# Attention scores on stacked high/low float32r operands, with q and k staged through a DRAM table

A Trainium2 kernel in raw Bass, reviewed for correctness before it was run.

## The reference

~~~python
import numpy as np
import jax
import jax.numpy as jnp
def _softmax(x, axis=-1):
    return jax.nn.softmax(x, axis=axis)
def _gelu(x):
    return jax.nn.gelu(x, approximate=True)
def _silu(x):
    return jax.nn.silu(x)
def _sigmoid(x):
    return jax.nn.sigmoid(x)
def _layernorm(x, axis=-1, eps=1e-05):
    m = jnp.mean(x, axis=axis, keepdims=True)
    v = jnp.var(x, axis=axis, keepdims=True)
    return (x - m) / jnp.sqrt(v + eps)
def _scatter_add(tgt, idx, src, axis=0):
    return tgt.at[idx].add(src)
def _segment_sum(src, seg, n):
    return jax.ops.segment_sum(src, seg, n)
kernel_name = 'mk_xattn_ffn_d1_seqx_r4_da2e3f'
def setup_inputs(seed: int=0):
    np.random.seed(seed)
    _w = jnp.asarray
    def _rec_inputs():
        import jax
        import jax.numpy as jnp
        _rk = jax.random.key(seed)
        x = 7.22e-05 + 1 * jax.random.normal(jax.random.fold_in(_rk, 1), (4, 512, 256), jnp.float32)
        _lenS = 512 - jax.random.randint(jax.random.fold_in(_rk, 7), (4,), 0, max(1, 512 // 4) + 1, jnp.int32)
        _lenS2 = 512 - jax.random.randint(jax.random.fold_in(_rk, 8), (4,), 0, max(1, 512 // 4) + 1, jnp.int32)
        _ctx_1024P = jax.random.normal(jax.random.fold_in(_rk, 11), (4, 16, 256), jnp.float32)
        _ctx_1024c = jax.random.dirichlet(jax.random.fold_in(_rk, 511), 0.3 * jnp.ones((16,), jnp.float32), (4, 512))
        _ctx_1024t = jnp.einsum('bsk,bkd->bsd', _ctx_1024c, _ctx_1024P)
        _ctx_1024t = _ctx_1024t * jax.lax.rsqrt(jnp.mean(jnp.square(_ctx_1024t)) + 1e-12) * 0.953939
        ctx_1024 = 4.13588e-05 + 0.999923 * (_ctx_1024t + 0.3 * jax.random.normal(jax.random.fold_in(_rk, 611), (4, 512, 256), jnp.float32))
        return (x, ctx_1024)
    x, ctx_1024 = _rec_inputs()
    def _L0_xattn_setup():
        import jax, jax.numpy as jnp
        import numpy as np
        B, N, E, H = (2, 1024, 256, 16)
        D = E // H
        SEG_LENS = (256, 512)
        DIL_RATES = (1, 2)
        def _dilated_attention(q, k, v, seg_lens, dil_rates):
            b, n, h, d = q.shape
            G = len(seg_lens)
            g = h // G
            scale = float(d) ** (-0.5)
            outs = []
            for i, (s, r) in enumerate(zip(seg_lens, dil_rates)):
                off = i % r
                hs = slice(i * g, (i + 1) * g)
                def _seg(x):
                    return x[:, :, hs, :].reshape(b, n // s, s, g, d)[:, :, off::r]
                qi, ki, vi = (_seg(q), _seg(k), _seg(v))
                scores = jnp.einsum('bnqhd,bnkhd->bnhqk', qi, ki) * scale
                attn = jax.nn.softmax(scores, axis=-1)
                x = jnp.einsum('bnhqk,bnkhd->bnqhd', attn, vi)
                og = jnp.zeros((b, n // s, s, g, d), q.dtype).at[:, :, off::r].set(x)
                outs.append(og.reshape(b, n, g, d))
            return jnp.concatenate(outs, axis=2)
        key = jax.random.key(seed)
        ks = jax.random.split(key, 8)
        w = lambda k, i, o: jax.random.normal(k, (i, o), jnp.float32) * (2.0 / (i + o)) ** 0.5
        return {'query': jax.random.normal(ks[0], (B, N, E), jnp.float32), 'key': jax.random.normal(ks[1], (B, N, E), jnp.float32), 'value': jax.random.normal(ks[2], (B, N, E), jnp.float32), 'Wq': w(ks[3], E, E), 'bq': jnp.zeros((E,), jnp.float32), 'Wk': w(ks[4], E, E), 'bk': jnp.zeros((E,), jnp.float32), 'Wv': w(ks[5], E, E), 'bv': jnp.zeros((E,), jnp.float32), 'Wg': w(ks[6], E, E), 'bg': jnp.zeros((E,), jnp.float32), 'Wo': w(ks[7], E, E), 'bo': jnp.zeros((E,), jnp.float32)}
    _L0_xattn_all = _L0_xattn_setup()
    _L0_xattn_in = {k: v for k, v in _L0_xattn_all.items() if k in ('Wq', 'bq', 'Wk', 'bk', 'Wv', 'bv', 'Wg', 'bg', 'Wo', 'bo')}
    del _L0_xattn_all
    def _L0_ffn_setup():
        import jax, jax.numpy as jnp
        import numpy as np
        TOP_K = 2
        def _swiglu_mlp(x, wgu, wd, inter):
            gu = x @ wgu
            a = jax.nn.silu(gu[:, :inter]) * gu[:, inter:]
            return a @ wd
        key = jax.random.key(seed)
        ks = jax.random.split(key, 6)
        H, I, E = (256, 704, 8)
        B, S = (2, 256)
        w = 0.02
        return {'x': jax.random.normal(ks[0], (B, S, H), jnp.float32), 'gate_w': jax.random.normal(ks[1], (H, E), jnp.float32) * w, 'base_wgu': jax.random.normal(ks[2], (H, 2 * I), jnp.float32) * w, 'base_wd': jax.random.normal(ks[3], (I, H), jnp.float32) * w, 'exp_wgu': jax.random.normal(ks[4], (E, H, 2 * I), jnp.float32) * w, 'exp_wd': jax.random.normal(ks[5], (E, I, H), jnp.float32) * w}
    _L0_ffn_all = _L0_ffn_setup()
    _L0_ffn_in = {k: v for k, v in _L0_ffn_all.items() if k in ('gate_w', 'base_wgu', 'base_wd', 'exp_wgu', 'exp_wd')}
    del _L0_ffn_all
    return {'x': x, 'ctx_1024': ctx_1024, 'L0_xattn_Wq': _L0_xattn_in['Wq'], 'L0_xattn_bq': _L0_xattn_in['bq'], 'L0_xattn_Wk': _L0_xattn_in['Wk'], 'L0_xattn_bk': _L0_xattn_in['bk'], 'L0_xattn_Wv': _L0_xattn_in['Wv'], 'L0_xattn_bv': _L0_xattn_in['bv'], 'L0_xattn_Wg': _L0_xattn_in['Wg'], 'L0_xattn_bg': _L0_xattn_in['bg'], 'L0_xattn_Wo': _L0_xattn_in['Wo'], 'L0_xattn_bo': _L0_xattn_in['bo'], 'L0_ffn_gate_w': _L0_ffn_in['gate_w'], 'L0_ffn_base_wgu': _L0_ffn_in['base_wgu'], 'L0_ffn_base_wd': _L0_ffn_in['base_wd'], 'L0_ffn_exp_wgu': _L0_ffn_in['exp_wgu'], 'L0_ffn_exp_wd': _L0_ffn_in['exp_wd']}
def reference(x, ctx_1024, L0_xattn_Wq, L0_xattn_bq, L0_xattn_Wk, L0_xattn_bk, L0_xattn_Wv, L0_xattn_bv, L0_xattn_Wg, L0_xattn_bg, L0_xattn_Wo, L0_xattn_bo, L0_ffn_gate_w, L0_ffn_base_wgu, L0_ffn_base_wd, L0_ffn_exp_wgu, L0_ffn_exp_wd):
    import jax
    import jax.numpy as jnp
    def _L0_xattn_ref(query, key, value, Wq, bq, Wk, bk, Wv, bv, Wg, bg, Wo, bo):
        import jax, jax.numpy as jnp
        import numpy as np
        B, N, E, H = (2, 1024, 256, 16)
        D = E // H
        SEG_LENS = (256, 512)
        DIL_RATES = (1, 2)
        def _dilated_attention(q, k, v, seg_lens, dil_rates):
            b, n, h, d = q.shape
            G = len(seg_lens)
            g = h // G
            scale = float(d) ** (-0.5)
            outs = []
            for i, (s, r) in enumerate(zip(seg_lens, dil_rates)):
                off = i % r
                hs = slice(i * g, (i + 1) * g)
                def _seg(x):
                    return x[:, :, hs, :].reshape(b, n // s, s, g, d)[:, :, off::r]
                qi, ki, vi = (_seg(q), _seg(k), _seg(v))
                scores = jnp.einsum('bnqhd,bnkhd->bnhqk', qi, ki) * scale
                attn = jax.nn.softmax(scores, axis=-1)
                x = jnp.einsum('bnhqk,bnkhd->bnqhd', attn, vi)
                og = jnp.zeros((b, n // s, s, g, d), q.dtype).at[:, :, off::r].set(x)
                outs.append(og.reshape(b, n, g, d))
            return jnp.concatenate(outs, axis=2)
        b, n, _ = query.shape
        q = query @ Wq + bq
        k = key @ Wk + bk
        v = value @ Wv + bv
        q = q.reshape(b, n, H, D)
        k = k.reshape(b, n, H, D)
        v = v.reshape(b, n, H, D)
        attn_out = _dilated_attention(q, k, v, SEG_LENS, DIL_RATES)
        attn_out = attn_out.reshape(b, n, E)
        gate = jax.nn.sigmoid(query @ Wg + bg)
        attn_out = gate * attn_out
        return attn_out @ Wo + bo
    def _L0_ffn_ref(x, gate_w, base_wgu, base_wd, exp_wgu, exp_wd):
        import jax, jax.numpy as jnp
        import numpy as np
        TOP_K = 2
        def _swiglu_mlp(x, wgu, wd, inter):
            gu = x @ wgu
            a = jax.nn.silu(gu[:, :inter]) * gu[:, inter:]
            return a @ wd
        orig_shape = x.shape
        H = orig_shape[-1]
        I = base_wd.shape[0]
        E = gate_w.shape[1]
        xt = x.reshape(-1, H)
        T = xt.shape[0]
        base_y = _swiglu_mlp(xt, base_wgu, base_wd, I)
        logits = xt @ gate_w
        probs = jax.nn.softmax(logits.astype(jnp.float32), axis=-1)
        topw, topi = jax.lax.top_k(probs, TOP_K)
        topw = topw / jnp.sum(topw, axis=-1, keepdims=True)
        topw = topw.astype(x.dtype)
        cw = jnp.zeros((T, E), x.dtype).at[jnp.arange(T)[:, None], topi].add(topw)
        out = base_y
        for e in range(E):
            ye = _swiglu_mlp(xt, exp_wgu[e], exp_wd[e], I)
            out = out + cw[:, e:e + 1] * ye
        return out.reshape(orig_shape)
    x = x + _L0_xattn_ref(_layernorm(x, axis=-1), ctx_1024, ctx_1024, L0_xattn_Wq, L0_xattn_bq, L0_xattn_Wk, L0_xattn_bk, L0_xattn_Wv, L0_xattn_bv, L0_xattn_Wg, L0_xattn_bg, L0_xattn_Wo, L0_xattn_bo)
    x = x + _L0_ffn_ref(_layernorm(x, axis=-1), L0_ffn_gate_w, L0_ffn_base_wgu, L0_ffn_base_wd, L0_ffn_exp_wgu, L0_ffn_exp_wd)
    return x
_drawn_inputs = setup_inputs
def setup_inputs(seed=0):
    import zlib
    import numpy as np
    out = dict(_drawn_inputs(seed))
    spreads = {'L0_xattn_bq': (0.0, 0.721),
     'L0_xattn_bk': (0.0, 0.8),
     'L0_xattn_bv': (0.0, 0.1),
     'L0_xattn_bg': (0.0, 0.8),
     'L0_xattn_bo': (0.0, 0.1)}
    factors = {'L0_ffn_gate_w': 3.384, 'L0_ffn_exp_wgu': 2.928, 'L0_ffn_exp_wd': 2.931}
    for name, (base, spread) in spreads.items():
        noise = np.random.default_rng([zlib.crc32(name.encode()), seed]).standard_normal(out[name].shape)
        drawn = base * np.exp(spread * noise) if base else spread * noise
        out[name] = jnp.asarray(drawn.astype(out[name].dtype))
    for name, factor in factors.items():
        out[name] = (out[name] * factor).astype(out[name].dtype)
    return out
~~~

## The kernel before

This version passed the check below.

Parts that the change does not touch are left out, as marked.

~~~python
from contextlib import ExitStack
import concourse.bass as bass
from concourse import mybir
F32 = mybir.dt.float32
F32R = mybir.dt.float32r
I32 = mybir.dt.int32
ALU = mybir.AluOpType
ACT = mybir.ActivationFunctionType
X = mybir.AxisListType.X
ds = bass.ds
P = 128
BATCH, NTOK, D = 4, 512, 256
T = BATCH * NTOK
KD = D // P
HEADS, HDIM = 16, 16
GH = HEADS // 2
SEG = 256
NSEG = T // SEG
UNITS = NSEG + BATCH
PAIRS = GH // 2
LN_EPS = 1e-5
F = 704
FB = 6
FSZ = [P] * (F // P) + [F % P]
E = 8
TOPK = 2
JOBS = T * TOPK // SEG + E - 1
COLS = 2 * (JOBS + 1)
ROWS = T + SEG
BIG = 3.0e38
def build(nc, x, ctx_in, Wq, bq, Wk, bk, Wv, bv, Wg, bg, Wo, bo, gate_w, base_wgu, base_wd,
          exp_wgu, exp_wd, out):
    xn_tab = nc.dram_tensor("xn_tab", (ROWS, D), F32, kind="Internal").ap()
    x_seg = x.rearrange("b (s p a) d -> (b s) p (a d)", p=P, a=2)
    ctx_seg = ctx_in.rearrange("b (s p a) d -> (b s) p (a d)", p=P, a=2)
    out_seg = out[0:T, :].rearrange("(s p a) d -> s p (a d)", p=P, a=2)
    xn_seg = xn_tab[0:T, :].rearrange("(s p a) d -> s p (a d)", p=P, a=2)
    es = ExitStack()
    with es:
        def sb(name, shape, dt=F32, where=None):
            return (where or es).enter_context(nc.sbuf_tensor(name, shape, dt))
        def ps(name, shape=(P, 512), where=None):
            return (where or es).enter_context(nc.psum_tensor(name, list(shape), F32))
        starts = []
        def sem(name, start=0):
            made = es.enter_context(nc.semaphore(name))
# ... lines 47 to 66 left out
        gT = sb("gT", [P, UNITS * SEG])
        attn = sb("attn", [P, UNITS * SEG])
        xn = [sb(f"xn{h}", [P, 2, D]) for h in range(2)]
        stats = [sb(f"stats{h}", [P, 2, 6]) for h in range(2)]
        mv = [sb(f"mv{h}", [P, 2, 2]) for h in range(2)]
        veps = [sb(f"veps{h}", [P, 2]) for h in range(2)]
        rstd = [sb(f"rstd{h}", [P, 2]) for h in range(2)]
        raw_gu0 = sb("raw_gu0", [P, KD, 2 * F])
        raw_d0 = sb("raw_d0", [P, FB, D])
        logits = sb("logits", [P, 2 * NSEG, E])
        early = ExitStack()
        ctx_s = [sb(f"ctx_s{h}", [P, 2 * D], where=early) for h in range(2)]
        xT = [sb(f"xT{h}", [P, KD, SEG], where=early) for h in range(2)]
        cT = [sb(f"cT{h}", [P, KD, SEG], where=early) for h in range(2)]
        qT = sb("qT", [P, UNITS * SEG], where=early)
        kT = sb("kT", [P, UNITS * SEG], where=early)
        v_all = sb("v_all", [P, UNITS * 2, P], where=early)
        km = [sb(f"km{r}", [P, 2, SEG], where=early) for r in range(PAIRS)]
        qs = [sb(f"qs{h}", [P, SEG], where=early) for h in range(2)]
        vpad = [sb(f"vpad{h}", [P, 2, GH, P], where=early) for h in range(2)]
        prob = [sb(f"prob{r}", [P, 2, 2, SEG], where=early) for r in range(2)]
        pT = [[sb(f"pT{r}{h}", [P, 2, SEG], where=early) for h in range(2)] for r in range(2)]
        nmax = [sb(f"nmax{r}", [P, 2, 2], where=early) for r in range(2)]
        rsum = [sb(f"rsum{h}", [P, 2, GH], where=early) for h in range(2)]
        rinv = [sb(f"rinv{h}", [P, 2, GH], where=early) for h in range(2)]
        rexp = [sb(f"rexp{h}", [P, 2, GH, HDIM], where=early) for h in range(2)]
        rts = [sb(f"rts{h}", [P, SEG], where=early) for h in range(2)]
        early.close()
        ag = [sb(f"ag{h}", [P, 3 * P]) for h in range(2)]
        x2T = [sb(f"x2T{h}", [P, KD, SEG]) for h in range(2)]
        shared = ExitStack()
        x2h = sb("x2h", [P, NSEG, KD, SEG], F32R, where=shared)
        x2l = sb("x2l", [P, NSEG, KD, SEG], F32R, where=shared)
        shared.close()
# ... lines 101 to 117 left out
        NT = 2 * NSEG
# ... lines 119 to 155 left out
        passed = sem("passed")
        consts = sem("consts")
        dv = sem("dv")
        gp = sem("gp")
        var_rdy = sem("var_rdy")
        rstd_rdy = sem("rstd_rdy")
        xn_rdy = sem("xn_rdy")
        xt_ps = sem("xt_ps", 2)
        ct_ps = sem("ct_ps", 2)
        xt_ev = sem("xt_ev", 1)
        ct_ev = sem("ct_ev", 1)
        q_ps, k_ps, g_ps1, v_ps = sem("q_ps"), sem("k_ps"), sem("g_ps1"), sem("v_ps", 2)
        q_ev, k_ev, ge_ev, v_ev = sem("q_ev", 1), sem("k_ev", 1), sem("ge_ev", 1), sem("v_ev", 1)
        bm_rdy = sem("bm_rdy")
        qs_rdy, vp_rdy, km_rdy = sem("qs_rdy"), sem("vp_rdy"), sem("km_rdy")
        s_ps = sem("s_ps", 9)
        m_rdy = sem("m_rdy")
        p_rdy = sem("p_rdy", 4)
        t_ps = sem("t_ps", 3)
        pt_ev = [sem(f"pt_ev{h}", 1) for h in range(2)]
        pv_ps = sem("pv_ps", 2)
        o_ev = sem("o_ev", 1)
        rt_ps = sem("rt_ps", 2)
        rexp_rdy, rts_rdy = sem("rexp_rdy"), sem("rts_rdy", 1)
# ... lines 180 to 211 left out
        block = es.enter_context(nc.Block())
        def alone(eng):
            eng.sem_inc(passed, 1)
        def view(t, *shape):
# ... lines 216 to 222 left out
        WEIGHT_LOADS = 14
        HOT = 8
        HOT0 = NSEG - 1 - TOPK * 2 * NSEG // HOT
        def raw_loads(h, n, size=16):
            return size * n + (size if h == 0 else 0)
        @block.sync
        def _(sp):
            def load_ctx(s, h):
                sp.dma_start(ctx_s[h][:, :], ctx_seg[s]).then_inc(ld_c[h], 16)
            for h in range(2):
                sp.dma_start(x_all[:, h, :], x_seg[h]).then_inc(ld_x[h], 16)
                load_ctx(h, h)
            sp.wait_ge(ld_w, 16 * WEIGHT_LOADS)
            sp.dma_start(x_all[:, 2:NSEG, :], x_seg[2:NSEG].rearrange("s p d -> p s d")).then_inc(ld_x2, 16)
            for made, start in starts:
                if start:
                    sp.sem_inc(made, start)
            with sp.Fori(1, NSEG // 2) as i:
                for h in range(2):
                    sp.wait_ge(ld_c[h], 16 * i)
                    alone(sp)
                    sp.wait_ge(ct_ps, at(ct_ps, 2 * i + (h - 1)))
                    load_ctx(2 * i + h, h)
            def load_gu(h, w):
                sp.dma_start(raw_gu[h][:, :, :], w.rearrange("(k p) f -> p k f", p=P)).then_inc(ld_gu[h], 16)
            def load_d(h, w):
                sp.dma_start(raw_d[h][:, 0:FB - 1, :],
                             w[0:(FB - 1) * P, :].rearrange("(k p) n -> p k n", p=P)).then_inc(ld_d[h], 16)
                sp.dma_start(raw_d[h][0:FSZ[-1], FB - 1, :], w[(FB - 1) * P:F, :]).then_inc(ld_d[h], 16)
            load_gu(0, base_wgu)
            load_d(0, base_wd)
            with sp.Fori(0, NSEG // 2) as i:
                for h in range(2):
                    sp.wait_ge(xn2_rdy, 2 * i + (h + 1))
                    alone(sp)
                    sp.wait_ge(xn2_st[h], at(xn2_st[h], 16 * i))
                    sp.dma_start(xn_seg[2 * i + h], xn[h][:, :, :].rearrange("p a d -> p (a d)")).then_inc(xn2_st[h], 16)
            sp.wait_ge(consts, 2)
            sp.dma_start(xn_tab[T:ROWS, :].rearrange("(a p) d -> p a d", a=2), zero[:, :, :]).then_inc(zero_st, 16)
            sp.dma_start(out[T:ROWS, :].rearrange("(a p) d -> p a d", a=2), zero[:, :, :]).then_inc(zero_st, 16)
            def expert_of(j):
                return ds(sp.value_load(jobi[0:1, ds(j, 1)], min_val=0, max_val=E - 1), 1)
            def expert_gu(j, h):
                sp.wait_ge(wl_rdy, FB * j)
                alone(sp)
                load_gu(h, exp_wgu[expert_of(j), :, :].rearrange("u k f -> (u k) f"))
            def expert_d(j, h):
# ... lines 270 to 309 left out
        def _(pool):
# ... lines 311 to 316 left out
            step(pool.affine_select(out=ident[:, :], in_=ident[:, :], compare_op=ALU.not_equal, fill=1.0,
                                    base=0, pattern=[[-1, P]], channel_multiplier=1))
            step(pool.memset(headmask[:, :], 1.0))
            step(pool.affine_select(out=headmask[:, :], in_=headmask[:, :], compare_op=ALU.is_ge, fill=0.0,
                                    base=0, pattern=[[-HDIM, GH]], channel_multiplier=1))
            step(pool.affine_select(out=headmask[:, :], in_=headmask[:, :], compare_op=ALU.is_ge, fill=0.0,
                                    base=HDIM - 1, pattern=[[HDIM, GH]], channel_multiplier=-1))
            step(pool.memset(halves[:, :], -0.5))
            step(pool.memset(ones[:, :], 1.0))
            step(pool.memset(tri[:, :], 1.0))
            step(pool.affine_select(out=tri[:, :], in_=tri[:, :], compare_op=ALU.is_gt, fill=0.0,
                                    base=0, pattern=[[1, P]], channel_multiplier=-1))
            for h in range(2):
                step(pool.memset(vpad[h][:, :, :, :], 0.0))
            pool.sem_inc(consts, 1)
            def rsqrt1(s, h):
                pool.wait_ge(var_rdy, s + 1)
                pool.tensor_tensor(rstd[h][:, :], veps[h][:, :], halves[:, :], ALU.pow).then_inc(rstd_rdy, 1)
            def operands(u, h):
                cols = ds(SEG * u, SEG)
                pool.wait_ge(s_ps, at(s_ps, 8 * u - 8))
                alone(pool)
                pool.tensor_copy(qs[h][:, :], qT[:, cols]).then_inc(qs_rdy, 1)
                for hp in range(PAIRS):
                    pool.wait_ge(s_ps, at(s_ps, 8 * u + (2 * hp - 6)))
                    alone(pool)
                    pool.tensor_tensor(km[hp][:, :, :],
                                       kT[:, cols].unsqueeze(1).to_broadcast([P, 2, SEG]),
                                       headmask[:, 2 * hp:2 * hp + 2].unsqueeze(2).to_broadcast([P, 2, SEG]),
                                       ALU.mult).then_inc(km_rdy, 1)
                pool.wait_ge(rt_ps, at(rt_ps, u - 1))
                alone(pool)
                for kb in range(2):
                    diag = vpad[h][:, kb, :, :].rearrange("p g c -> p (g c)")
                    last = pool.tensor_copy(
                        bass.AP(diag.tensor, diag.offset, [list(diag.ap[0]), [P + HDIM, GH], [1, HDIM]]),
                        v_all[:, ds(2 * u + kb, 1), :].rearrange("p u (g c) -> p (u g) c", g=GH))
                last.then_inc(vp_rdy, 1)
            for h in range(2):
                rsqrt1(h, h)
            with pool.Fori(0, NSEG // 2 - 1) as i:
                for h in range(2):
                    rsqrt1(2 * i + (h + 2), h)
            pool.wait_ge(q_ev, at(q_ev, 1))
            pool.wait_ge(k_ev, at(k_ev, 1))
            pool.wait_ge(v_ev, at(v_ev, 1))
            operands(0, 0)
            pool.wait_ge(q_ev, at(q_ev, NSEG))
            pool.wait_ge(k_ev, at(k_ev, NSEG))
            pool.wait_ge(v_ev, at(v_ev, NSEG))
            operands(1, 1)
            with pool.Fori(1, UNITS // 2) as i:
                for h in range(2):
                    operands(2 * i + h, h)
            pool.tensor_tensor(x_all[:, :, :].rearrange("p s (a d) -> p (s a) d", a=2),
                               x_all[:, :, :].rearrange("p s (a d) -> p (s a) d", a=2),
                               bo_b[:, :].unsqueeze(1).to_broadcast([P, 2 * NSEG, D]), ALU.add).then_inc(xbo_rdy, 1)
            pool.wait_ge(o_ev, at(o_ev, UNITS))
            def rsqrt2(s, h):
                pool.wait_ge(var2, s + 1)
                pool.tensor_tensor(rstd[h][:, :], veps[h][:, :], halves[:, :], ALU.pow).then_inc(rstd2, 1)
            def token_low2(s, h):
                pool.wait_ge(x2h_rdy, at(x2h_rdy, s + 1))
                alone(pool)
                pool.tensor_tensor(x2l[:, ds(s, 1), :, :].rearrange("p u k t -> p (u k) t"), x2T[h][:, :, :],
                                   x2h[:, ds(s, 1), :, :].rearrange("p u k t -> p (u k) t").bitcast(F32),
                                   ALU.subtract).then_inc(x2l_rdy, 1)
            def low_down(m, r, blocks=range(FB)):
                for fb in blocks:
                    sz = FSZ[fb]
                    pool.wait_ge(wd_rdy, FB * m + (fb + 1))
                    pool.tensor_tensor(wl_d[0:sz, fb, :], raw_d[r][0:sz, fb, :],
                                       wh_d[0:sz, fb, :].bitcast(F32), ALU.subtract).then_inc(wdl_rdy, 1)
            for h in range(2):
                rsqrt2(h, h)
# ... lines 392 to 410 left out
            def gather(j, h):
                pool.wait_ge(tj_ps, at(tj_ps, j))
                alone(pool)
                pool.tensor_copy(slot_g[:, :], toki[:, ds(2 * j, 2)]).then_inc(sg_cp, 1)
                pool.wait_ge(sg_cp, j + 1)
                alone(pool)
# ... lines 417 to 419 left out
            def scatter(j, h, first=False):
                if not first:
                    for a in range(2):
                        pool.wait_ge(scat[a], 16 * j)
                    alone(pool)
                pool.tensor_copy(slot_s[:, :], toki[:, ds(2 * j, 2)]).then_inc(ss_cp, 1)
                pool.wait_ge(ss_cp, at(ss_cp, j + 1))
                pool.wait_ge(y_rdy, at(y_rdy, j + (NSEG + 1)))
                alone(pool)
                for a in range(2):
                    pool.indirect_dma_start(out[:, :], bass.IndirectOffsetOnAxis(slot_s[:, a:a + 1], 0),
                                            y_s[h][:, a, :], None, compute_op=ALU.add).then_inc(scat[a], 16)
            def expert_job(j, h, n, last=False, previous="job"):
                if not last:
# ... lines 434 to 455 left out
        def _(sc):
            loads = [(w_s[:, :, :], w.rearrange("(k p) o -> p k o", p=P)) for w_s, w in
                     ((wq_s, Wq), (wk_s, Wk), (wg_s, Wg), (wv_s, Wv), (wo_s, Wo), (gw_s, gate_w))]
            for n, b in enumerate((bq, bk, bg)):
                for ob in range(2):
                    loads.append((bias_s[:, n, ob:ob + 1], b[ob * P:(ob + 1) * P].rearrange("(p u) -> p u", u=1)))
            loads += [(bv_b[:, :], bv.partition_broadcast(P)), (bo_b[:, :], bo.partition_broadcast(P))]
            for dst, src in loads:
                sc.dma_start(dst, src).then_inc(ld_w, 16)
            assert len(loads) == WEIGHT_LOADS
            sc.wait_ge(ld_w, 16 * WEIGHT_LOADS)
            sc.activation(bias_m[:, :], bias_s[:, 0, :], ACT.Copy, scale=0.25).then_inc(bm_rdy, 1)
            sc.wait_ge(bm_rdy, 1)
            def input_tile(s, h):
                sc.wait_ge(xt_ps, at(xt_ps, s + 1))
                sc.wait_ge(v_ps, at(v_ps, s - 1))
                sc.activation(xT[h][:, :, :], view(bank[0], KD, SEG), ACT.Copy).then_inc(xt_ev, 1)
            def projected(s):
                g0, g1 = ds(SEG * s, SEG), ds(T + P * s, P)
                sc.wait_ge(q_ps, s + 1)
                sc.activation(qT[:, g0], bank[2][:, 0:SEG], ACT.Identity, bias=bias_m[:, 0:1], scale=0.25)
                sc.activation(qT[:, g1], bank[2][:, SEG:SEG + P], ACT.Identity, bias=bias_m[:, 1:2],
                              scale=0.25).then_inc(q_ev, 1)
                sc.wait_ge(g_ps1, s + 1)
                sc.activation(gT[:, g0], bank[4][:, 0:SEG], ACT.Sigmoid, bias=bias_s[:, 2, 0:1])
                sc.activation(gT[:, g1], bank[4][:, SEG:SEG + P], ACT.Sigmoid,
                              bias=bias_s[:, 2, 1:2]).then_inc(ge_ev, 1)
            input_tile(0, 0)
            with sc.Fori(0, NSEG // 2 - 1) as i:
                for h in range(2):
                    input_tile(2 * i + (h + 1), 1 - h)
                    projected(2 * i + h)
            input_tile(NSEG - 1, 1)
            projected(NSEG - 2)
            projected(NSEG - 1)
            def exps(g, h, hp):
                r = g % 2 if isinstance(g, int) else hp % 2
                sc.wait_ge(t_ps, at(t_ps, 2 * g - 2))
                for qb in range(2):
                    sc.wait_ge(m_rdy, 2 * g + (qb + 1))
                    for k in range(2):
                        last = sc.activation(prob[r][:, qb, k, :], view(bank[2 * r + qb], 2, SEG)[:, k, :],
                                             ACT.Exp, bias=nmax[r][:, qb, k:k + 1],
                                             accum_out=rsum[h][:, qb, 2 * hp + k:2 * hp + k + 1])
                    last.then_inc(p_rdy, 1)
            def evacuate(g, hp):
                r = hp % 2
                sc.wait_ge(t_ps, at(t_ps, 2 * g + 2))
                sc.wait_ge(pv_ps, at(pv_ps, g - 1))
                sc.activation(pT[r][1][:, :, :], view(bank[5], 2, SEG), ACT.Copy).then_inc(pt_ev[1], 1)
            def attend(i, last_units=False):
                for c in range(2 * PAIRS):
# ... lines 508 to 512 left out
                    if c % PAIRS == PAIRS - 1:
                        h = c // PAIRS
                        sc.wait_ge(rt_ps, at(rt_ps, 2 * i + (h + 1)))
                        sc.wait_ge(o_ev, at(o_ev, 2 * i + h))
                        sc.activation(rts[h][:, :], bank[7][:, 0:SEG], ACT.Copy).then_inc(rts_rdy, 1)
            exps(0, 0, 0)
            exps(1, 0, 1)
# ... lines 520 to 523 left out
            def high_down(m, r, fb):
                sz = FSZ[fb]
                sc.activation(wh_d[0:sz, fb, :], raw_d[r][0:sz, fb, :], ACT.Copy).then_inc(wd_rdy, 1)
            def attention_tile(s, h):
                sc.wait_ge(xo_ps, at(xo_ps, s - 1))
                sc.activation(ag[h][:, 0:SEG], attn[:, ds(SEG * s, SEG)], ACT.Copy)
                sc.activation(ag[h][:, SEG:SEG + P], attn[:, ds(P * s + T, P)], ACT.Copy).then_inc(ag_rdy, 1)
            def tokens2(s, h):
                sc.wait_ge(t2_ps, at(t2_ps, s + 1))
                sc.wait_ge(lg_ps, at(lg_ps, s - 1))
                sc.wait_ge(x2l_rdy, at(x2l_rdy, s - 1))
                sc.activation(x2T[h][:, :, :], view(bank[2 + h], KD, SEG), ACT.Copy).then_inc(t2_ev, 1)
                sc.activation(x2h[:, ds(s, 1), :, :].rearrange("p u k t -> p (u k) t"),
                              view(bank[2 + h], KD, SEG), ACT.Copy).then_inc(x2h_rdy, 1)
            sc.wait_ge(gated, UNITS)
            for h in range(2):
                attention_tile(h, h)
# ... lines 541 to 554 left out
            def act_high(m, fb):
                sz = FSZ[fb]
                sc.wait_ge(a_rdy, at(a_rdy, FB * m + (fb + 1)))
                sc.wait_ge(dn_ps, at(dn_ps, FB * m + (fb - 5)))
                sc.activation(act_h[0:sz, fb, :], act[fb % 2][0:sz, :], ACT.Copy).then_inc(ah_rdy, 1)
            def token_high(j, h):
                sc.wait_ge(tj_ps, at(tj_ps, j + 1))
                sc.activation(xjh[h][:, :, :], view(bank[6], KD, SEG), ACT.Copy).then_inc(xjh_rdy, 1)
            def split_down(j, h, fb):
                sc.wait_ge(dn_ps, at(dn_ps, FB * j + (FB * (NSEG - 1) + fb + 1)))
                high_down(j + 1, h, fb)
            def weigh(j, h):
# ... lines 567 to 571 left out
                ins.then_inc(y_rdy, 1)
            def mlp(m, j=None, h=None, n=None, n_next=1, own=True, following=True, previous=True):
                for fb in range(FB):
                    silu(m, fb)
# ... lines 576 to 608 left out
        def _(pe):
            pe.wait_ge(consts, 1)
            pe.wait_ge(ld_w, 16 * WEIGHT_LOADS)
            def transposes(dst, src):
# ... lines 613 to 631 left out
            def projections(s, h):
# ... lines 633 to 636 left out
                project(s, 3, wk_s, cT[h], k_ps, k_ev)
                pe.wait_ge(v_ev, at(v_ev, s))
                for a in range(2):
                    n = P if a == 0 else D
# ... lines 641 to 643 left out
                last.then_inc(v_ps, 1)
            input_tiles(0, 0, 1)
            with pe.Fori(0, NSEG // 2 - 1) as i:
                for h in range(2):
                    input_tiles(2 * i + (h + 1), 1 - h, i + (h + 1))
                    projections(2 * i + h, h)
            input_tiles(NSEG - 1, 1, NSEG // 2)
            projections(NSEG - 2, 0)
            projections(NSEG - 1, 1)
            def scores(g, u, h, hp):
                if hp == 0:
                    pe.wait_ge(qs_rdy, u + 1)
                pe.wait_ge(km_rdy, g + 1)
                for qb in range(2):
                    pe.wait_ge(p_rdy, at(p_rdy, 2 * g + (qb - 3)))
                    pe.matmul(bank[2 * (hp % 2) + qb][:, :], qs[h][:, qb * P:(qb + 1) * P],
                              km[hp][:, :, :].rearrange("p k t -> p (k t)"), start=True, stop=True).then_inc(s_ps, 1)
            def transpose_probs(g, hp):
                pe.wait_ge(p_rdy, at(p_rdy, 2 * g + 2))
                for k in range(2):
                    pe.wait_ge(pt_ev[k], at(pt_ev[k], g))
                    for kb in range(2):
                        for qb in range(2):
                            last = pe.transpose(bank[4 + k][:, kb * SEG + qb * P:kb * SEG + (qb + 1) * P],
                                                prob[hp % 2][:, qb, k, kb * P:(kb + 1) * P], ident[:, :])
                    last.then_inc(t_ps, 1)
            def values(g, u, h, hp):
                if hp == 0:
                    pe.wait_ge(vp_rdy, u + 1)
                    pe.wait_ge(o_ev, at(o_ev, u))
                for k in range(2):
# ... lines 675 to 679 left out
                last.then_inc(pv_ps, 1)
                if hp == PAIRS - 1:
                    pe.wait_ge(rexp_rdy, u + 1)
                    pe.wait_ge(rts_rdy, at(rts_rdy, u))
                    for qb in range(2):
                        last = pe.transpose(bank[7][:, qb * P:(qb + 1) * P],
                                            rexp[h][:, qb, :, :].rearrange("p g c -> p (g c)"), ident[:, :])
                    last.then_inc(rt_ps, 1)
            def attend(i, last_units=False):
                for c in range(2 * PAIRS):
                    g = 8 * i + c
                    if not (last_units and c + 2 >= 2 * PAIRS):
                        n = c + 2
                        scores(g + 2, 2 * i + n // PAIRS, (n // PAIRS) % 2, n % PAIRS)
                    if not (last_units and c + 1 >= 2 * PAIRS):
                        transpose_probs(g + 1, (c + 1) % PAIRS)
                    values(g, 2 * i + c // PAIRS, c // PAIRS, c % PAIRS)
            for evacuated in (q_ev, k_ev, v_ev, ge_ev):
                pe.wait_ge(evacuated, at(evacuated, NSEG))
            scores(0, 0, 0, 0)
            scores(1, 0, 0, 1)
            transpose_probs(0, 0)
            with pe.Fori(0, UNITS // 2 - 1) as i:
                attend(i)
            attend(UNITS // 2 - 1, True)
            def out_project(s, h):
                pe.wait_ge(ag_rdy, s + 1)
                pe.wait_ge(x1_rdy, at(x1_rdy, s - 1))
                xo = view(bank[h], 2, D)
                even, odd, group1 = (ag[h][:, c * P:(c + 1) * P] for c in range(3))
                pe.matmul(xo[:, 0, :], even, wo_s[:, 0, :], start=True, stop=True)
                pe.matmul(xo[:, 1, :], odd, wo_s[:, 0, :], start=True, stop=False)
                pe.matmul(xo[:, 1, :], group1, wo_s[:, 1, :], start=False, stop=True).then_inc(xo_ps, 1)
            def router_logits(s, h, next_one=True):
                pe.wait_ge(xn2_rdy, s + 1)
                pe.wait_ge(x2h_rdy, at(x2h_rdy, s - 1))
# ... lines 716 to 744 left out
            def down(m, fb, h):
# ... lines 746 to 759 left out
                last.then_inc(dn_ps, 1)
            def mlp(m, h, high, low, previous=True, each=None, job=None):
                for fb in range(FB):
                    if job is not None:
# ... lines 764 to 773 left out
                    if each:
                        each(fb)
            def shared(s, h, previous=True, each=None, job=None):
                def tokens(t):
                    return lambda kd: t[:, ds(s, 1), kd, :].rearrange("p u t -> p (u t)")
                pe.wait_ge(x2l_rdy, at(x2l_rdy, s + 1))
                mlp(s, h, tokens(x2h), tokens(x2l), previous, each, job)
            def count_tokens(fb):
                if fb == 0:
                    pe.wait_ge(m_in, 1)
                    mem = member[:, :, :].rearrange("p t e -> p (t e)")
                    pe.matmul(bank[7][:, 0:P], tri[:, :], mem, start=True, stop=True)
                    pe.matmul(bank[7][:, P:2 * P], ones[:, :], mem, start=True, stop=True).then_inc(pre_ps, 1)
            slots = bank[7][:, 0:2 * COLS]
            def place_tokens(s):
                def each(fb):
                    for c in range(2 * fb - 2, 2 * fb) if 0 < fb <= HOT // 2 else ():
                        pe.wait_ge(hot_rdy, HOT * s + (c + 1 - HOT0 * HOT))
                        pe.matmul(slots, hot[c % 4][:, :], val[c % 4][:, :, :].rearrange("p v c -> p (v c)"),
                                  start=False, stop=False, skip_group_check=True).then_inc(hot_ps, 1)
                return each
            def job_tokens(j, h, n):
# ... lines 796 to 798 left out
                transposes(bank[6], xg[h]).then_inc(tj_ps, 1)
            def expert_job(j, h, n_next=None, previous=True):
                def each(fb):
                    if fb == 3 and n_next is not None:
# ... lines 803 to 812 left out
            pe.matmul(slots, ones[:, :], val[0][:, :, :].rearrange("p v c -> p (v c)"), start=True, stop=False,
                      skip_group_check=True).then_inc(hot_ps, 1)
            with pe.Fori(0, (NSEG - 1 - HOT0) // 2) as i:
                for h in range(2):
# ... lines 817 to 828 left out
        def _(ve):
# ... lines 830 to 844 left out
            def variance(src, h, done):
# ... lines 846 to 852 left out
                chained()
                ve.tensor_scalar(veps[h][:, :], mv[h][:, :, 1], LN_EPS, None, ALU.add).then_inc(done, 1)
            def normalise(src, h, done):
                for a in range(2):
                    last = ve.tensor_scalar(xn[h][:, a, :], src[:, a, :], mv[h][:, a, 0:1], rstd[h][:, a:a + 1],
                                            ALU.subtract, ALU.mult)
                last.then_inc(done, 1)
            def seg_rows(s):
                return x_all[:, ds(s, 1), :].rearrange("p u (a d) -> p (u a) d", a=2)
            def context_tile(s, h):
                ve.wait_ge(ct_ps, at(ct_ps, s + 1))
                ve.wait_ge(v_ps, at(v_ps, s - 1))
                ve.tensor_copy(cT[h][:, :, :], view(bank[1], KD, SEG)).then_inc(ct_ev, 1)
            def norm(s, h):
                ve.wait_ge(rstd_rdy, s + 1)
                ve.wait_ge(xt_ps, at(xt_ps, s - 1))
                normalise(seg_rows(s), h, xn_rdy)
            def keys(s):
                ve.wait_ge(k_ps, s + 1)
                ve.tensor_scalar(kT[:, ds(SEG * s, SEG)], bank[3][:, 0:SEG], bias_s[:, 1, 0:1], None, ALU.add)
                ve.tensor_scalar(kT[:, ds(T + P * s, P)], bank[3][:, SEG:SEG + P], bias_s[:, 1, 1:2], None,
                                 ALU.add).then_inc(k_ev, 1)
            def values_of(s):
                ve.wait_ge(v_ps, at(v_ps, s + 1))
                pv = view(bank[5], 2, D)
                ve.tensor_tensor(v_all[:, ds(2 * s, 2), :], pv[:, :, 0:P],
                                 bv_b[:, 0:P].unsqueeze(1).to_broadcast([P, 2, P]), ALU.add)
                ve.tensor_tensor(v_all[:, ds(2 * NSEG + s, 1), :].rearrange("p u f -> p (u f)"), pv[:, 1, P:D],
                                 bv_b[:, P:D], ALU.add).then_inc(v_ev, 1)
            def project_steps(s, h, ahead=2):
                if ahead >= 1:
                    context_tile(s + 1, 1 - h)
                if ahead >= 2:
                    variance(seg_rows(s + 2), h, var_rdy)
                keys(s)
                if ahead >= 2:
                    norm(s + 2, h)
                values_of(s)
            for h in range(2):
                ve.wait_ge(ld_x[h], 16)
                variance(seg_rows(h), h, var_rdy)
            for h in range(2):
                norm(h, h)
            context_tile(0, 0)
            ve.wait_ge(ld_x2, 16)
            with ve.Fori(0, NSEG // 2 - 1) as i:
                loop_of(i, 8)
                for h in range(2):
# ... lines 901 to 903 left out
            project_steps(NSEG - 1, 1, ahead=0)
            def maxima(g, hp):
                for qb in range(2):
                    ve.wait_ge(s_ps, at(s_ps, 2 * g + (qb + 1)))
                    ve.tensor_reduce(nmax[hp % 2][:, qb, :], view(bank[2 * (hp % 2) + qb], 2, SEG), X, ALU.max,
                                     negate=True).then_inc(m_rdy, 1)
            def evacuate(g, hp):
                ve.wait_ge(t_ps, at(t_ps, 2 * g + 1))
                ve.wait_ge(pv_ps, at(pv_ps, g - 1))
                ve.tensor_copy(pT[hp % 2][0][:, :, :], view(bank[4], 2, SEG)).then_inc(pt_ev[0], 1)
            def attend(i, last_units=False):
                for c in range(2 * PAIRS):
# ... lines 916 to 927 left out
                    if c % PAIRS == PAIRS - 1:
                        ve.wait_ge(rts_rdy, at(rts_rdy, u + 1))
                        ve.tensor_tensor(attn[:, ds(SEG * u, SEG)], bank[6][:, 0:SEG], rts[h][:, :],
                                         ALU.mult).then_inc(o_ev, 1)
                        ve.wait_ge(o_ev, at(o_ev, u + 1))
                        ve.tensor_tensor(attn[:, ds(SEG * u, SEG)], attn[:, ds(SEG * u, SEG)], gT[:, ds(SEG * u, SEG)],
                                         ALU.mult).then_inc(gated, 1)
            ve.wait_ge(ge_ev, at(ge_ev, NSEG))
            maxima(0, 0)
# ... lines 937 to 945 left out
            def low_up(m, r, fb):
                ve.wait_ge(wh_rdy, FB * m + (fb + 1))
                ve.tensor_tensor(gu(wl_gu, fb), gu(raw_gu[r], fb), gu(wh_gu, fb).bitcast(F32),
                                 ALU.subtract).then_inc(wl_rdy, 1)
            ve.wait_ge(o_ev, at(o_ev, UNITS))
            def residual1(s, h):
                ve.wait_ge(xo_ps, at(xo_ps, s + 1))
                ve.tensor_tensor(seg_rows(s), seg_rows(s), view(bank[h], 2, D), ALU.add).then_inc(x1_rdy, 1)
                ve.wait_ge(x1_rdy, at(x1_rdy, s + 1))
                variance(seg_rows(s), h, var2)
# ... lines 956 to 986 left out
            def route_top():
                ve.wait_ge(lg_ps, at(lg_ps, NSEG))
                step(ve.tensor_copy(logits[:, :, :], view(bank[7], 2 * NSEG, E)))
                ve.wait_ge(consts, 2)
                top(0, logits[:, :, :])
            def route_second():
                step(ve.scalar_tensor_tensor(out=l2[:, :, :], in0=sel[:, 0, :, :], scalar=-BIG, in1=logits[:, :, :],
                                             op0=ALU.mult, op1=ALU.add))
                top(1, l2[:, :, :])
                ve.tensor_tensor(wexp[:, 0, :], m1[:, 1, :], m1[:, 0, :], ALU.subtract).then_inc(dif_rdy, 1)
                ve.tensor_tensor(member[:, :, :], sel[:, 0, :, :], sel[:, 1, :, :], ALU.add).then_inc(m_in, 1)
            def route_weights():
                ve.wait_ge(ex_rdy, 1)
# ... lines 1000 to 1046 left out
            def one_hot(s, c):
# ... lines 1048 to 1052 left out
                ve.tensor_scalar(val[c % 4][:, 1, :], iota[:, 0:COLS], col_of[:, k], wt_of[:, k],
                                 ALU.is_equal, ALU.mult).then_inc(hot_rdy, 1)
            def gate(m, fb):
                sz = FSZ[fb]
# ... lines 1057 to 1060 left out
                ve.tensor_tensor(act[fb % 2][0:sz, :], sg[fb % 2][0:sz, :], bank[2 + fb % 2][0:sz, 0:SEG],
                                 ALU.mult).then_inc(a_rdy, 1)
            def act_low(m, fb):
                sz = FSZ[fb]
                ve.wait_ge(ah_rdy, at(ah_rdy, FB * m + (fb + 1)))
                ve.tensor_tensor(act_l[0:sz, fb, :], act[fb % 2][0:sz, :], act_h[0:sz, fb, :].bitcast(F32),
                                 ALU.subtract).then_inc(al_rdy, 1)
            def slot_table():
                ve.wait_ge(hot_ps, at(hot_ps, TOPK * NT + 1))
# ... lines 1070 to 1076 left out
            def residual(s, h, n):
                ve.wait_ge(dn_ps, at(dn_ps, FB * s + FB))
                ve.wait_ge(out_st[h], at(out_st[h], 16 * n - 16))
                ve.tensor_tensor(y_s[h][:, :, :], seg_rows(s), view(bank[4 + h], 2, D), ALU.add).then_inc(y_rdy, 1)
            def token_low(j, h):
                ve.wait_ge(xjh_rdy, j + 1)
                ve.tensor_tensor(xjl[h][:, :, :], view(bank[6], KD, SEG), xjh[h][:, :, :].bitcast(F32),
                                 ALU.subtract).then_inc(xjl_rdy, 1)
            def mlp(m, each=lambda fb: None, job=None, h=None, n_next=None):
                for fb in range(FB):
# ... lines 1087 to 1125 left out
_INS = ["x", "ctx_1024"] + [f"L0_xattn_{w}{g}" for g in "qkvgo" for w in ("W", "b")] + \
       ["L0_ffn_gate_w", "L0_ffn_base_wgu", "L0_ffn_base_wd", "L0_ffn_exp_wgu", "L0_ffn_exp_wd"]
def kernel(**inputs):
# ... lines 1129 to 1133 left out
    for name in _INS:
        a = np.ascontiguousarray(inputs[name])
        arrays[name] = a
        args.append(nc.dram_tensor(name, a.shape, mybir.dt.from_np(a.dtype), kind="ExternalInput").ap())
    args.append(nc.dram_tensor("out", (ROWS, D), F32, kind="ExternalOutput").ap())
# ... lines 1139 to 1142 left out
~~~

## The change

The change replaces the fp32 score matmuls by float32r ones that keep nearly fp32 accuracy. Each projected q and k segment is split into a rounded high part and a low remainder, stored to `qk_tab`, and loaded back per unit so that the four high/low products of a head pair stack along the 128 contraction rows. Zeros in `k_st` separate the two heads of a pair, so one matmul per query block still yields both heads' scores. The Pool engine no longer builds masked keys; it only makes the low parts and pads the values.

~~~diff
--- before.py
+++ after.py
@@ -30,8 +30,9 @@
 BIG = 3.0e38
 def build(nc, x, ctx_in, Wq, bq, Wk, bk, Wv, bv, Wg, bg, Wo, bo, gate_w, base_wgu, base_wd,
           exp_wgu, exp_wd, out):
     xn_tab = nc.dram_tensor("xn_tab", (ROWS, D), F32, kind="Internal").ap()
+    qk_tab = nc.dram_tensor("qk_tab", (UNITS, 4, P, SEG), F32, kind="Internal").ap()
     x_seg = x.rearrange("b (s p a) d -> (b s) p (a d)", p=P, a=2)
     ctx_seg = ctx_in.rearrange("b (s p a) d -> (b s) p (a d)", p=P, a=2)
     out_seg = out[0:T, :].rearrange("(s p a) d -> s p (a d)", p=P, a=2)
     xn_seg = xn_tab[0:T, :].rearrange("(s p a) d -> s p (a d)", p=P, a=2)
@@ -77,13 +78,13 @@
         early = ExitStack()
         ctx_s = [sb(f"ctx_s{h}", [P, 2 * D], where=early) for h in range(2)]
         xT = [sb(f"xT{h}", [P, KD, SEG], where=early) for h in range(2)]
         cT = [sb(f"cT{h}", [P, KD, SEG], where=early) for h in range(2)]
-        qT = sb("qT", [P, UNITS * SEG], where=early)
-        kT = sb("kT", [P, UNITS * SEG], where=early)
+        qk32 = [sb(f"qk32{h}", [P, 2, SEG + P], where=early) for h in range(2)]
+        qk_hl = [sb(f"qk_hl{h}", [P, 4, SEG + P], F32R, where=early) for h in range(2)]
         v_all = sb("v_all", [P, UNITS * 2, P], where=early)
-        km = [sb(f"km{r}", [P, 2, SEG], where=early) for r in range(PAIRS)]
-        qs = [sb(f"qs{h}", [P, SEG], where=early) for h in range(2)]
+        q_st = [sb(f"q_st{h}", [P, PAIRS, SEG], F32R, where=early) for h in range(2)]
+        k_st = [sb(f"k_st{h}", [P, PAIRS, 2 * SEG], F32R, where=early) for h in range(2)]
         vpad = [sb(f"vpad{h}", [P, 2, GH, P], where=early) for h in range(2)]
         prob = [sb(f"prob{r}", [P, 2, 2, SEG], where=early) for r in range(2)]
         pT = [[sb(f"pT{r}{h}", [P, 2, SEG], where=early) for h in range(2)] for r in range(2)]
         nmax = [sb(f"nmax{r}", [P, 2, 2], where=early) for r in range(2)]
@@ -166,9 +167,12 @@
         ct_ev = sem("ct_ev", 1)
         q_ps, k_ps, g_ps1, v_ps = sem("q_ps"), sem("k_ps"), sem("g_ps1"), sem("v_ps", 2)
         q_ev, k_ev, ge_ev, v_ev = sem("q_ev", 1), sem("k_ev", 1), sem("ge_ev", 1), sem("v_ev", 1)
         bm_rdy = sem("bm_rdy")
-        qs_rdy, vp_rdy, km_rdy = sem("qs_rdy"), sem("vp_rdy"), sem("km_rdy")
+        qkh_rdy, qkl_rdy = sem("qkh_rdy"), sem("qkl_rdy", 2)
+        qk_stored = [sem(f"qk_stored{h}", 1) for h in range(2)]
+        ld_unit = [sem(f"ld_unit{h}") for h in range(2)]
+        vp_rdy = sem("vp_rdy")
         s_ps = sem("s_ps", 9)
         m_rdy = sem("m_rdy")
         p_rdy = sem("p_rdy", 4)
         t_ps = sem("t_ps", 3)
@@ -228,8 +232,25 @@
         @block.sync
         def _(sp):
             def load_ctx(s, h):
                 sp.dma_start(ctx_s[h][:, :], ctx_seg[s]).then_inc(ld_c[h], 16)
+            def store_qk(i, h):
+                sp.wait_ge(qkl_rdy, at(qkl_rdy, 2 * i + (h + 1)))
+                alone(sp)
+                sp.wait_ge(qk_stored[h], at(qk_stored[h], 32 * i))
+                sp.dma_start(qk_tab[ds(2 * i + h, 1), :, :, :].rearrange("u j p t -> p (u j) t"),
+                             qk_hl[h][:, :, 0:SEG].bitcast(F32)).then_inc(qk_stored[h], 16)
+                sp.dma_start(qk_tab[ds(NSEG + i, 1), :, :, h * P:(h + 1) * P].rearrange("u j p t -> p (u j) t"),
+                             qk_hl[h][:, :, SEG:SEG + P].bitcast(F32)).then_inc(qk_stored[h], 16)
+            def load_unit(u, h):
+                tab = qk_tab[ds(u, 1), :, :, :].rearrange("u j (g r) t -> (u j) r g t", g=PAIRS)
+                for c in range(4):
+                    rows = slice(2 * HDIM * c, 2 * HDIM * (c + 1))
+                    sp.dma_start(q_st[h][rows, :, :].bitcast(F32), tab[2 * (c // 2)]).then_inc(ld_unit[h], 16)
+                    for k in range(2):
+                        rows = slice(HDIM * (2 * c + k), HDIM * (2 * c + k + 1))
+                        sp.dma_start(k_st[h][rows, :, k * SEG:(k + 1) * SEG].bitcast(F32),
+                                     tab[1 + 2 * (c % 2)][k * HDIM:(k + 1) * HDIM]).then_inc(ld_unit[h], 16)
             for h in range(2):
                 sp.dma_start(x_all[:, h, :], x_seg[h]).then_inc(ld_x[h], 16)
                 load_ctx(h, h)
             sp.wait_ge(ld_w, 16 * WEIGHT_LOADS)
@@ -242,16 +263,30 @@
                     sp.wait_ge(ld_c[h], 16 * i)
                     alone(sp)
                     sp.wait_ge(ct_ps, at(ct_ps, 2 * i + (h - 1)))
                     load_ctx(2 * i + h, h)
+                    store_qk(i - 1, h)
+            sp.wait_ge(consts, 1)
+            for h in range(2):
+                sp.wait_ge(qk_stored[h], at(qk_stored[h], 32))
+                load_unit(h, h)
+            for h in range(2):
+                store_qk(NSEG // 2 - 1, h)
             def load_gu(h, w):
                 sp.dma_start(raw_gu[h][:, :, :], w.rearrange("(k p) f -> p k f", p=P)).then_inc(ld_gu[h], 16)
             def load_d(h, w):
                 sp.dma_start(raw_d[h][:, 0:FB - 1, :],
                              w[0:(FB - 1) * P, :].rearrange("(k p) n -> p k n", p=P)).then_inc(ld_d[h], 16)
                 sp.dma_start(raw_d[h][0:FSZ[-1], FB - 1, :], w[(FB - 1) * P:F, :]).then_inc(ld_d[h], 16)
             load_gu(0, base_wgu)
             load_d(0, base_wd)
+            for h in range(2):
+                sp.wait_ge(qk_stored[h], at(qk_stored[h], 32 * (NSEG // 2)))
+            with sp.Fori(1, UNITS // 2) as i:
+                for h in range(2):
+                    sp.wait_ge(s_ps, at(s_ps, 16 * i + (8 * h - 8)))
+                    alone(sp)
+                    load_unit(2 * i + h, h)
             with sp.Fori(0, NSEG // 2) as i:
                 for h in range(2):
                     sp.wait_ge(xn2_rdy, 2 * i + (h + 1))
                     alone(sp)
@@ -326,25 +361,19 @@
             step(pool.memset(tri[:, :], 1.0))
             step(pool.affine_select(out=tri[:, :], in_=tri[:, :], compare_op=ALU.is_gt, fill=0.0,
                                     base=0, pattern=[[1, P]], channel_multiplier=-1))
             for h in range(2):
+                step(pool.memset(k_st[h][:, :, :].bitcast(F32), 0.0))
                 step(pool.memset(vpad[h][:, :, :, :], 0.0))
             pool.sem_inc(consts, 1)
             def rsqrt1(s, h):
                 pool.wait_ge(var_rdy, s + 1)
                 pool.tensor_tensor(rstd[h][:, :], veps[h][:, :], halves[:, :], ALU.pow).then_inc(rstd_rdy, 1)
-            def operands(u, h):
-                cols = ds(SEG * u, SEG)
-                pool.wait_ge(s_ps, at(s_ps, 8 * u - 8))
-                alone(pool)
-                pool.tensor_copy(qs[h][:, :], qT[:, cols]).then_inc(qs_rdy, 1)
-                for hp in range(PAIRS):
-                    pool.wait_ge(s_ps, at(s_ps, 8 * u + (2 * hp - 6)))
-                    alone(pool)
-                    pool.tensor_tensor(km[hp][:, :, :],
-                                       kT[:, cols].unsqueeze(1).to_broadcast([P, 2, SEG]),
-                                       headmask[:, 2 * hp:2 * hp + 2].unsqueeze(2).to_broadcast([P, 2, SEG]),
-                                       ALU.mult).then_inc(km_rdy, 1)
+            def qk_low(s, h):
+                pool.wait_ge(qkh_rdy, s + 1)
+                pool.tensor_tensor(qk_hl[h][:, 2:4, :], qk32[h][:, :, :], qk_hl[h][:, 0:2, :].bitcast(F32),
+                                   ALU.subtract).then_inc(qkl_rdy, 1)
+            def pad_values(u, h):
                 pool.wait_ge(rt_ps, at(rt_ps, u - 1))
                 alone(pool)
                 for kb in range(2):
                     diag = vpad[h][:, kb, :, :].rearrange("p g c -> p (g c)")
@@ -356,19 +385,15 @@
                 rsqrt1(h, h)
             with pool.Fori(0, NSEG // 2 - 1) as i:
                 for h in range(2):
                     rsqrt1(2 * i + (h + 2), h)
-            pool.wait_ge(q_ev, at(q_ev, 1))
-            pool.wait_ge(k_ev, at(k_ev, 1))
-            pool.wait_ge(v_ev, at(v_ev, 1))
-            operands(0, 0)
-            pool.wait_ge(q_ev, at(q_ev, NSEG))
-            pool.wait_ge(k_ev, at(k_ev, NSEG))
+                    qk_low(2 * i + h, h)
+            for h in range(2):
+                qk_low(NSEG - 2 + h, h)
             pool.wait_ge(v_ev, at(v_ev, NSEG))
-            operands(1, 1)
-            with pool.Fori(1, UNITS // 2) as i:
-                for h in range(2):
-                    operands(2 * i + h, h)
+            with pool.Fori(0, UNITS // 2) as i:
+                for h in range(2):
+                    pad_values(2 * i + h, h)
             pool.tensor_tensor(x_all[:, :, :].rearrange("p s (a d) -> p (s a) d", a=2),
                                x_all[:, :, :].rearrange("p s (a d) -> p (s a) d", a=2),
                                bo_b[:, :].unsqueeze(1).to_broadcast([P, 2 * NSEG, D]), ALU.add).then_inc(xbo_rdy, 1)
             pool.wait_ge(o_ev, at(o_ev, UNITS))
@@ -469,26 +494,31 @@
             def input_tile(s, h):
                 sc.wait_ge(xt_ps, at(xt_ps, s + 1))
                 sc.wait_ge(v_ps, at(v_ps, s - 1))
                 sc.activation(xT[h][:, :, :], view(bank[0], KD, SEG), ACT.Copy).then_inc(xt_ev, 1)
-            def projected(s):
+            def projected(s, h, stored):
                 g0, g1 = ds(SEG * s, SEG), ds(T + P * s, P)
                 sc.wait_ge(q_ps, s + 1)
-                sc.activation(qT[:, g0], bank[2][:, 0:SEG], ACT.Identity, bias=bias_m[:, 0:1], scale=0.25)
-                sc.activation(qT[:, g1], bank[2][:, SEG:SEG + P], ACT.Identity, bias=bias_m[:, 1:2],
+                sc.wait_ge(qkl_rdy, at(qkl_rdy, s - 1))
+                sc.activation(qk32[h][:, 0, 0:SEG], bank[2][:, 0:SEG], ACT.Identity, bias=bias_m[:, 0:1], scale=0.25)
+                sc.activation(qk32[h][:, 0, SEG:SEG + P], bank[2][:, SEG:SEG + P], ACT.Identity, bias=bias_m[:, 1:2],
                               scale=0.25).then_inc(q_ev, 1)
                 sc.wait_ge(g_ps1, s + 1)
                 sc.activation(gT[:, g0], bank[4][:, 0:SEG], ACT.Sigmoid, bias=bias_s[:, 2, 0:1])
                 sc.activation(gT[:, g1], bank[4][:, SEG:SEG + P], ACT.Sigmoid,
                               bias=bias_s[:, 2, 1:2]).then_inc(ge_ev, 1)
+                sc.wait_ge(q_ev, at(q_ev, s + 1))
+                sc.wait_ge(k_ev, at(k_ev, s + 1))
+                sc.wait_ge(qk_stored[h], at(qk_stored[h], stored))
+                sc.activation(qk_hl[h][:, 0:2, :], qk32[h][:, :, :], ACT.Copy).then_inc(qkh_rdy, 1)
             input_tile(0, 0)
             with sc.Fori(0, NSEG // 2 - 1) as i:
                 for h in range(2):
                     input_tile(2 * i + (h + 1), 1 - h)
-                    projected(2 * i + h)
+                    projected(2 * i + h, h, 32 * i)
             input_tile(NSEG - 1, 1)
-            projected(NSEG - 2)
-            projected(NSEG - 1)
+            projected(NSEG - 2, 0, 16 * (NSEG - 2))
+            projected(NSEG - 1, 1, 16 * (NSEG - 2))
             def exps(g, h, hp):
                 r = g % 2 if isinstance(g, int) else hp % 2
                 sc.wait_ge(t_ps, at(t_ps, 2 * g - 2))
                 for qb in range(2):
@@ -649,16 +679,15 @@
                     projections(2 * i + h, h)
             input_tiles(NSEG - 1, 1, NSEG // 2)
             projections(NSEG - 2, 0)
             projections(NSEG - 1, 1)
-            def scores(g, u, h, hp):
+            def scores(g, h, hp, n):
                 if hp == 0:
-                    pe.wait_ge(qs_rdy, u + 1)
-                pe.wait_ge(km_rdy, g + 1)
+                    pe.wait_ge(ld_unit[h], 16 * 12 * n)
                 for qb in range(2):
                     pe.wait_ge(p_rdy, at(p_rdy, 2 * g + (qb - 3)))
-                    pe.matmul(bank[2 * (hp % 2) + qb][:, :], qs[h][:, qb * P:(qb + 1) * P],
-                              km[hp][:, :, :].rearrange("p k t -> p (k t)"), start=True, stop=True).then_inc(s_ps, 1)
+                    pe.matmul(bank[2 * (hp % 2) + qb][:, :], q_st[h][:, hp, qb * P:(qb + 1) * P],
+                              k_st[h][:, hp, :], start=True, stop=True).then_inc(s_ps, 1)
             def transpose_probs(g, hp):
                 pe.wait_ge(p_rdy, at(p_rdy, 2 * g + 2))
                 for k in range(2):
                     pe.wait_ge(pt_ev[k], at(pt_ev[k], g))
@@ -689,16 +718,16 @@
                 for c in range(2 * PAIRS):
                     g = 8 * i + c
                     if not (last_units and c + 2 >= 2 * PAIRS):
                         n = c + 2
-                        scores(g + 2, 2 * i + n // PAIRS, (n // PAIRS) % 2, n % PAIRS)
+                        scores(g + 2, (n // PAIRS) % 2, n % PAIRS, i + n // (2 * PAIRS) + 1)
                     if not (last_units and c + 1 >= 2 * PAIRS):
                         transpose_probs(g + 1, (c + 1) % PAIRS)
                     values(g, 2 * i + c // PAIRS, c // PAIRS, c % PAIRS)
             for evacuated in (q_ev, k_ev, v_ev, ge_ev):
                 pe.wait_ge(evacuated, at(evacuated, NSEG))
-            scores(0, 0, 0, 0)
-            scores(1, 0, 0, 1)
+            scores(0, 0, 0, 1)
+            scores(1, 0, 1, 1)
             transpose_probs(0, 0)
             with pe.Fori(0, UNITS // 2 - 1) as i:
                 attend(i)
             attend(UNITS // 2 - 1, True)
@@ -866,12 +895,13 @@
             def norm(s, h):
                 ve.wait_ge(rstd_rdy, s + 1)
                 ve.wait_ge(xt_ps, at(xt_ps, s - 1))
                 normalise(seg_rows(s), h, xn_rdy)
-            def keys(s):
+            def keys(s, h):
                 ve.wait_ge(k_ps, s + 1)
-                ve.tensor_scalar(kT[:, ds(SEG * s, SEG)], bank[3][:, 0:SEG], bias_s[:, 1, 0:1], None, ALU.add)
-                ve.tensor_scalar(kT[:, ds(T + P * s, P)], bank[3][:, SEG:SEG + P], bias_s[:, 1, 1:2], None,
+                ve.wait_ge(qkl_rdy, at(qkl_rdy, s - 1))
+                ve.tensor_scalar(qk32[h][:, 1, 0:SEG], bank[3][:, 0:SEG], bias_s[:, 1, 0:1], None, ALU.add)
+                ve.tensor_scalar(qk32[h][:, 1, SEG:SEG + P], bank[3][:, SEG:SEG + P], bias_s[:, 1, 1:2], None,
                                  ALU.add).then_inc(k_ev, 1)
             def values_of(s):
                 ve.wait_ge(v_ps, at(v_ps, s + 1))
                 pv = view(bank[5], 2, D)
@@ -883,9 +913,9 @@
                 if ahead >= 1:
                     context_tile(s + 1, 1 - h)
                 if ahead >= 2:
                     variance(seg_rows(s + 2), h, var_rdy)
-                keys(s)
+                keys(s, h)
                 if ahead >= 2:
                     norm(s + 2, h)
                 values_of(s)
             for h in range(2):
~~~

## The check

The check is the build for the chip, then a run in the instruction-level simulator with its race detector on. The run must end, and the outputs must be finite and agree with the reference within bounds. The ways it can end:

A. it passes
B. a data race: two accesses to the same memory (SBUF, PSUM or DRAM) that nothing orders, a PSUM bank conflict among them
C. a semaphore race: a wait that different increments can meet, or an increment or clear that is not ordered with a wait and can change what the wait sees
D. deadlock or hang: instructions wait on each other for ever, whether the build finds the cycle, the simulator stops, or the run times out
E. NaN or inf turns up in an output or on the way
F. wrong values: finite, but they differ from the reference by more than the check allows
G. a read of memory that was never written or still holds another tile's data, or an access out of bounds
H. the build refuses the kernel: no space, an operand or instruction that the hardware rules do not allow, or a check of the builder such as low-precision accumulation
I. the chip stops the program with an error

## The review, before the run

**Layout.** `qk_hl` holds q-high, k-high, q-low and k-low at j = 0..3. In `load_unit`, `tab[2 * (c // 2)]` gives q-high, q-high, q-low, q-low, and `tab[1 + 2 * (c % 2)]` gives k-high, k-low, k-high, k-low. All four products appear. "(g r)" with g=4 makes r=32, which is two heads of 16 rows. Head k fills rows 16(2c+k) and columns k·256 onward; the rest of `k_st` is zero. Unit 8+i receives its column halves from segments 2i and 2i+1. The layout is correct.

**qk32.** ACT writes slot 0 and DVE slot 1. Both first wait `at(qkl_rdy, s - 1)`, so `qk_low(s-2)` has read the buffer, and that follows ACT's own copy. ACT then waits for q_ev and k_ev at s+1 before the copy. Safe.

**qk_hl.** ACT waits `qk_stored[h]` at 32·i, which covers both 16-count stores of every earlier segment of that parity. The tail value 16·(8−2) = 96 equals 32·3. Pool writes the low half only after `qkh_rdy`, hence after that wait. Safe.

**DRAM table.** Loads of units 0 and 1 follow 32 counts on their own parity. Later loads follow 32·4 = 128 on both, so the half-rows of units 8 to 11 are complete. Stores for h=0 and h=1 interleave 512-byte runs in one row but share no byte.

**q_st, k_st.** Pool's zeroing precedes `consts`, and SP waits `consts` ≥ 1. Each load makes 4·(1+2) = 12 DMAs, so 192 counts per unit; PE waits `16 * 12 * n`. In `attend`, n = i + (c+2)//8 + 1 is the unit's round at both places where hp is 0. Reuse waits s_ps at 16i+8h−8 = 8(u−1), which is all eight matmuls of unit u−2. PE had already waited for that unit's loads, so the DMA write-after-write is ordered too.

**Deadlock.** SP now waits for `qkl_rdy` of segment s−2 before issuing context s+1. `qk_low(s-2)` needs projections s−2, context no later than s−1, and `rsqrt1(s)`. `variance(s)` runs in `project_steps(s-2)` ahead of `keys`. `norm(s+2)` needs `rsqrt1(s+2)`, which Pool reaches after `qk_low(s-1)`; of DVE's work that needs nothing later than `keys(s-1)`, already issued. No cycle was found. Starting counts of 2 and 1 make the first-trip waits 1 or more.

**SBUF.** qT, kT, km and qs gave back 34 KiB per partition. The new tiles take 6+12+8+16 = 42 KiB. The permanent tiles plus the early group come to roughly 180 KiB, below the 208 KiB usable according to the Trainium skill (SBUF — State Buffer). The visible late tiles reuse the early region only after `gated` or `o_ev` reaches UNITS, and the new DMA reads and writes precede that through PE.

**PSUM and matmul shape.** Banks and their waits are unchanged. The output is 512 fp32 columns, one bank. Both operands are F32R.

**Pool order.** `pad_values` keeps its rt_ps wait, and v_ev at NSEG still precedes the x_all bias add.

**Numerics.** High plus low with all four products loses far less than a single rounded pass. The feed-forward part already relies on the same kind of split.

**Least trusted place.** The F32R operands are filled through F32 views: `q_st[h][rows, :, :].bitcast(F32)` by DMA, and `k_st` also by an F32 memset. Every F32R operand whose producer is visible in the earlier version was written by an engine instruction with F32R output. The bits are already rounded, since `qk_hl` was written as F32R and zero is exact. The view is also needed on the SP queue: the Trainium skill (DMA: Bandwidth & Descriptors) counts any float32r destination as a cast, which only GpSimd's queue may do. A builder that demands an F32R producer dtype would still refuse this; nothing shown establishes such a rule.

Chances: A 70%, B 5%, C 2%, D 3%, E 1%, F 4%, G 1%, H 13%, I 1%.

Forecast: A

## The result

The version passed the check.

## Why

The change moves q and k through two-slot rings and a DRAM table. It holds because every reuse waits on a count that the true reader produces. The pass shows that build, race detector and comparison accept it; the reasons below come from counting in the code.

**Projection ring.** ACT writes slot 0 of `qk32[h]` and DVE slot 1, both after `qkl_rdy` at s−1. That count means `qk_low(s-2)` has read the slot, and `qk_low` itself follows the ACT copy through `qkh_rdy`. ACT then waits for `q_ev` and `k_ev` at s+1 before copying. Without the `k_ev` wait, the copy could take an old or unwritten key half.

**Store ring.** One `store_qk` adds 32 to `qk_stored[h]`. `projected(2 * i + h, h, 32 * i)` therefore waits until all i earlier segments of that parity have left `qk_hl[h]`. The tail value 16·6 = 96 equals 32·3. With 48 in the tail instead, the new high part of segment 7 could overwrite a store still in flight.

**Table.** Units 0 and 1 each come from one segment, so 32 counts on their own parity suffice. Units 8 to 11 are built from two segments each. The waits at `32 * (NSEG // 2)`, taken on both parities, come before the later loads. They cover each parity's last segment: its own unit (6 or 7) and half the columns of unit 11. The earlier segments are already covered, because `store_qk` waits for 32·i on its own parity before it issues.

**Operand ring.** `load_unit` issues 4·(1+2) = 12 DMAs, or 192 counts. PE waits `16 * 12 * n` at `hp == 0`. In `attend`, n = c + 2 hits `hp == 0` at 4 and at 8, giving rounds i+1 (slot 1) and i+2 (slot 0). If the term `n // (2 * PAIRS)` were missing, the n = 8 case would pass on the old round and could read the slot's previous unit or a partly loaded one. SP refills at 16i + 8h − 8 = 8(u−1) matmuls, which completes unit u−2 in that slot. The 12 DMAs share one semaphore, but only full multiples are awaited, and the next round starts only after PE has consumed the last.

**Zeros.** Pool clears all of `k_st` before `consts`, and SP waits `consts` before its first load. The loads write only the 16-row by 256-column blocks of each head, at the same places every round, so the off-head zeros survive. The first load is also ordered after the clearing by a longer chain: PE's own `consts` wait, the projections, `qkl_rdy`, the store and `qk_stored`. The wait on SP states that order directly.

**No cycle.** SP now stores segment s−2 before it fetches context s+1. That store needs `qk_low(s-2)`, which needs projections of s−2 and contexts up to s−1, all loaded earlier. `variance(seg_rows(s + 2), h, var_rdy)` and `keys(s, h)` stand before `norm(s + 2, h)` in `project_steps`. DVE therefore issues what Pool needs before it waits for `rstd_rdy`.

**Values.** The row blocks pair q-high and q-low with k-high and k-low in all four combinations, so the sum is (qh + ql)(kh + kl). Dropping the cross terms would leave errors of the size of one F32R rounding.

**Not settled.** The build accepted F32R operands filled through `.bitcast(F32)` by DMA and memset. Loading them without that view is not run. The size of the remaining error and the effect on time are not shown.

## On a chip

The pass leaves open whether the chip rounds float32r in the ScalarE copy and in the matmul as the simulator does, and so how close the four-product scores come there. Nothing shown states that rounding. That the DMA counts carry over rests on the new waits asking for the full total of each batch, which the Trainium skill (DMA: Bandwidth & Descriptors) gives as the point where all data has landed.

## The review in hindsight

The forecast was right. The deciding step was turning each new wait into a count: 32 per `store_qk`, 192 per unit load, and 8(u−1) score matmuls before a refill, with n checked at both places where `hp` is 0. The deadlock paragraph followed SP, Pool and DVE in code order instead of trusting the new store position.

The largest doubt, H at 13%, concerned F32R operands filled through F32 views. The pass closes it for this kernel's DMAs from the Internal `qk_tab` and its memset. The review argued from the code that the bits were already rounded, and it claimed no builder rule it could not show.

One small gap: it noted that the rest of `k_st` is zero but did not spell out that the loads hit the same blocks in every round. That is why a single memset is enough.

## What to carry to other kernels

When on-chip data is rerouted through a DRAM table, count the DMAs per transfer and check that every waiter asks for the full multiple, including a reader that assembles its data from several writers. When several DMAs share a semaphore, check that the next batch cannot start before the last one's full count has been waited for. For operands padded once with zeros, check that the clearing is ordered before the first load and that no later load writes into the padding.
